# A change to a kernel

A Trainium2 kernel in raw Bass. Each change is traced through the code before it is run; then its result is given, and at the end why.

## The inputs

From the reference program:

~~~python
kernel_name = 'mk_gnn_resnorm_d4_gnn_r32_1eed57'
~~~

The reference program's inputs, by name, type and shape:

~~~text
x: float32 [50000, 128]
src: int32 [100000]
dst: int32 [100000]
L0_gnn_W1: float32 [128, 256]
L0_gnn_b1: float32 [256]
L0_gnn_W2: float32 [256, 128]
L0_gnn_b2: float32 [128]
L1_gnn_ws0: float32 [128, 256]
L1_gnn_wn0: float32 [128, 256]
L1_gnn_b0: float32 [256]
L1_gnn_ws1: float32 [256, 256]
L1_gnn_wn1: float32 [256, 256]
L1_gnn_b1: float32 [256]
L1_gnn_ws2: float32 [256, 128]
L1_gnn_wn2: float32 [256, 128]
L1_gnn_b2: float32 [128]
L2_gnn_W_msg: float32 [128, 128]
L2_gnn_b_msg: float32 [128]
L2_gnn_W_att: float32 [256, 1]
L2_gnn_b_att: float32 [1]
L2_gnn_W_ih: float32 [384, 128]
L2_gnn_b_ih: float32 [384]
L2_gnn_W_hh: float32 [384, 128]
L2_gnn_b_hh: float32 [384]
L2_gnn_gamma: float32 [128]
L2_gnn_beta: float32 [128]
L3_gnn_W_neigh: float32 [128, 128]
L3_gnn_b_neigh: float32 [128]
L3_gnn_W_self: float32 [128, 128]
L3_gnn_b_self: float32 [128]
~~~

## The kernel

This version passes the check below. Parts that the changes do not touch are left out, as marked.

~~~python
import math
from contextlib import ExitStack
import concourse.bass as bass
from concourse import mybir
F32 = mybir.dt.float32
F32R = mybir.dt.float32r
BF16 = mybir.dt.bfloat16
I32 = mybir.dt.int32
U32 = mybir.dt.uint32
ALU = mybir.AluOpType
ACT = mybir.ActivationFunctionType
AX_X = mybir.AxisListType.X
P = 128
# ... lines 14 to 16 left out
EDGES = 100000
BLK = 4
GRP = BLK * P
T = -(-NODES // GRP)
# ... lines 21 to 23 left out
SG = 4
SGN = SG * GRP
NSG = -(-T // SG)
KL = 5
K = 1 + SG * (KL - 1)
SLOTS = NSG * K
CELLS_ALL = NSG * SG * KL
BATCH = ((0, 5), (5, 9), (9, 13), (13, 17))
BATCHMAX = 5
SPARE = 80
EC = -(-EDGES // P)
TAIL = EDGES - (P - 1) * EC
FULL = EDGES // (P * P)
LEFT = EDGES - FULL * P * P
LEAD = 4
CW = 800
PER = GRP // P * 2
COLS = CW // PER
OFFS = 6
# ... lines 43 to 55 stand in the diff
PADV = 2000000
MW = D + 4
KEEP = 4
# ... lines 59 to 68 left out
LOW = [window(kl)[0] for kl in range(KL)]
WIDE = [window(kl)[1] - window(kl)[0] for kl in range(KL)]
WMAX = max(SG * SPARE, max(WIDE))
# ... lines 72 to 77 left out
def is_first(t, slots=2):
    return isinstance(t, int) and t < slots
# ... lines 80 to 83 left out
PASSED = []
def first_slot(c):
# ... lines 86 to 95 stand in the diff
        self.t = d if j is None else j * unroll + d
        self.u = d % 2
# ... lines 98 to 129 left out
def build_program(nc, x, src, dst, w1, b1, w2, b2, ws0, wn0, sb0, ws1, wn1, sb1, ws2, wn2, sb2,
# ... lines 131 to 133 left out
    def sb(name, shape, dt=F32):
        return top.enter_context(nc.sbuf_tensor(name, shape, dt))
# ... lines 136 to 154 left out
    deg_d = dram("deg_d", (T, GRP))
    dinv_d = dram("dinv_d", (T, GRP))
# ... lines 157 to 163 stand in the diff
    selfinv_n = sb("selfinv_n", [P, T * BLK])
    iota = sb("iota", [P, GRP])
    ident = sb("ident", [P, P])
    own = sb("own", [P, 1])
# ... lines 168 to 174 stand in the diff
    bn_a = sb("bn_a", [P, 1])
    bn_c = sb("bn_c", [P, 1])
# ... lines 177 to 201 left out
    bank = [top.enter_context(nc.psum_tensor(f"bank{i}", [P, 512], F32)) for i in range(8)]
    class Phase:
# ... lines 204 to 211 left out
        def pair(self, name, shape, dt=F32, n=2):
            return [self.tile(f"{name}{u}", shape, dt) for u in range(n)]
        def sem(self, name):
            self.own_sems.append(nc.alloc_semaphore(f"{self.name}_{name}"))
            return self.own_sems[-1]
        def sems(self, name, n=2):
            return [self.sem(f"{name}{u}") for u in range(n)]
# ... lines 219 to 243 left out
    def sort_and_scale():
        with ExitStack() as ctx:
            ph = Phase(ctx, "so")
            tmp, sem = ph.tile, ph.sem
            BL = FULL + 1
            si, di, ni = (tmp(n, [P, BL, P], I32) for n in ("src_i", "dst_i", "next_i"))
# ... lines 250 to 252 left out
            seen, total = tmp("seen", [P, 5]), tmp("total", [P, 5])
            ones, zeros = tmp("ones", [P, P]), tmp("zeros", [P, 512], BF16)
            below, corner = tmp("below", [P, P]), tmp("corner", [P, P])
            idxi = tmp("iota_i", [P, GRP], I32)
# ... lines 257 to 270 stand in the diff
            base = tmp("base", [P, COLS + 1])
# ... lines 272 to 278 stand in the diff
            parts = [tmp(f"parts{u}", [P, P, PACK], BF16) for u in range(PARTS)]
            filled, node, near = (tmp(n, [P, CELLS_ALL]) for n in ("filled", "node", "near"))
            spare = tmp("spare", [P, NSG])
            lows_i = node[:, :].bitcast(I32)
# ... lines 283 to 295 stand in the diff
            parted, started, ready = sem("parted"), sem("started"), sem("ready")
            picked, moved, judged, judgement = sem("picked"), sem("moved"), sem("judged"), sem("judgement")
# ... lines 298 to 300 left out
            loaded, scaled, stored = ph.sems("loaded", AHEAD), sem("scaled"), ph.sems("stored", AHEAD)
# ... lines 302 to 307 left out
            def spread(small):
                return small[:, 0:COLS].rearrange("p (j o) -> p j o", o=1).broadcast_to([P, COLS, PER])
            def by_group(tile):
                return tile[:, :].rearrange("p (t b) -> p t b", b=BLK)
# ... lines 312 to 344 stand in the diff
                    if t == T - 1:
                        sp.dma_start(xin[t % AHEAD][0:LASTP],
                                     x[(T - 1) * GRP:NODES, :].rearrange("(p b) f -> p (b f)", b=BLK))\
                          .then_inc(loaded[t % AHEAD], 16)
                    else:
                        sp.dma_start(xin[t % AHEAD], group_of(x[0:(T - 1) * GRP, :], t))\
                          .then_inc(loaded[t % AHEAD], 16)
                sp.wait_ge(padded, 2)
                many = FULL * P * P
                rest = LEFT // P
                for tile, e, off in ((si, src, 0), (di, dst, 0), (ni, dst, 1)):
# ... lines 356 to 360 left out
                    sp.dma_start(tile[rest:rest + 1, FULL, 0:LEFT - rest * P - off],
                                 e[off + many + rest * P:EDGES].rearrange("(o p) -> o p", o=1)).then_inc(got, 16)
                for t in range(FRESH):
                    load_rows(t)
                sp.wait_ge(padded, 4)
                for to, what in loads:
                    sp.dma_start(to, what, allow_slow_non_contiguous=True).then_inc(weighted, 16)
                sp.wait_ge(freed, 1)
                for t in range(FRESH, FRESH + SPENT):
                    load_rows(t)
                for t in range(T):
                    if t == JUDGED_AT:
                        sp.wait_ge(freed, 2)
# ... lines 374 to 376 left out
                    sp.dma_start(group_of(t_x0[0:NPAD, :], t), xin[t % AHEAD])\
                      .then_inc(stored[t % AHEAD], 16)
                    if 0 <= t - 2 < T - AHEAD:
                        sp.wait_ge(stored[(t - 2) % AHEAD], (t - 2) // AHEAD * 16 + 16)
                        load_rows(t - 2 + AHEAD)
                sp.wait_ge(copied, 2)
                sp.dma_start(dinv_d, rows[0]).then_inc(kept_d, 16)
                sp.dma_start(inv_d, rows[1]).then_inc(kept_d, 16)
                sp.wait_ge(kept_d, 32)
                sp.wait_ge(weighted, 16 * len(loads))
# ... lines 387 to 393 stand in the diff
                pe.wait_ge(marked, 1)
                for n in range(BL):
                    last = pe.transpose(bank[2 + n // 4][:, n % 4 * P:(n % 4 + 1) * P], coded[:, n, :], ident[:, :])
# ... lines 397 to 401 left out
                pe.wait_ge(kept, 4)
                for n in range(2):
                    pe.matmul(bank[2 + n][:, :], zeros[:, 0:P], zeros[:, :], start=True, stop=False,
                              skip_group_check=True)
                pe.wait_ge(parted, 1)
                pe.matmul(bank[0][:, 0:COLS], ones[:, :], part[:, :], start=True, stop=True).then_inc(started, 1)
                def shift_piece(i):
                    pe.wait_ge(cummed, i + 1)
                    a, b = PIECES[i]
                    pe.matmul(bank[1][:, a:b], below[:, :], cum[:, a + 1:b + 1, BLK - 1], start=True, stop=False,
                              skip_group_check=True)
                    pe.matmul(bank[1][:, a:b], corner[:, :], cum[:, a:b, BLK - 1], start=False, stop=True,
                              skip_group_check=True).then_inc(shifted, 1)
                for n in range(ROUNDS):
# ... lines 416 to 418 left out
                    for c0 in range(n * PACK, min(n * PACK + PACK, EC)):
                        to, off = max(first_slot(c0), 0), first_slot(c0)
                        while to < min(off + OFFS, CELLS_ALL):
# ... lines 422 to 428 left out
                            to = upto
                        to, off = max(first_cell(c0), 0), first_cell(c0)
                        while to < min(off + CELLS, T * BLK):
# ... lines 432 to 437 left out
                            to = upto
                    last.then_inc(moved, 1)
                    for i in range(len(PIECES)):
                        if n == LAST_ROUND[i]:
                            shift_piece(i)
                pe.wait_ge(judged, 1)
                pe.matmul(bank[0][:, 0:5], ones[:, :], seen[:, :], start=True, stop=True).then_inc(judgement, 1)
                pe.wait_ge(inverted, len(PIECES))
                for i, tile in enumerate((dinv_n, inv_n)):
                    for k in range(BLK):
                        last = pe.transpose(bank[2 + i][0:T, k * P:(k + 1) * P], by_group(tile)[:, :, k], ident[:, :])
                last.then_inc(flipped, 1)
# ... lines 450 to 457 stand in the diff
                    act.activation(root[:, a:b, :], root[:, a:b, :], ACT.Sqrt).then_inc(rooted, 1)
                take_root(0)
                for t in range(T):
                    for i, (a, b) in enumerate(PIECES):
                        if t == a:
                            act.wait_ge(inverted, i + 1)
                    act.wait_ge(loaded[t % AHEAD], t // AHEAD * 16 + 16)
                    for b in range(BLK):
                        f = slice(b * D, (b + 1) * D)
                        last = act.activation(xin[t % AHEAD][:, f], xin[t % AHEAD][:, f], ACT.Copy,
                                              scale=col(dinv_n, t * BLK + b))
# ... lines 469 to 473 left out
            def _(dve):
                steps = [0]
                def then(ins):
                    steps[0] += 1
                    ins.then_inc(chain, 1)
                    dve.wait_ge(chain, steps[0])
# ... lines 480 to 488 stand in the diff
                dve.memset(s_t[:, 0:LEAD], 0.0)
                dve.memset(start[:, :], 0.0)
# ... lines 491 to 508 stand in the diff
                then(dve.tensor_tensor(ends_, df_, nf_, ALU.not_equal))
# ... lines 510 to 527 stand in the diff
                dve.tensor_tensor(above[:, :], d[:, :], bound[:, :], ALU.is_ge)
                then(dve.tensor_copy(i1[:, :], d_t[:, :]))
                dve.wait_ge(started, 1)
                then(dve.tensor_copy(start[:, 1:COLS + 1], bank[0][:, 0:COLS]))
# ... lines 532 to 546 left out
                dve.tensor_scalar(i2[:, :], i1[:, :], 2, None, ALU.logical_shift_right)
                then(dve.tensor_tensor(b[:, :], b[:, :], over[:, :], ALU.mult))
                dve.tensor_scalar(i3[:, :], i1[:, :], BLK - 1, None, ALU.bitwise_and)
                then(dve.tensor_tensor(c[:, :], c[:, :], b[:, :], ALU.add))
# ... lines 551 to 557 stand in the diff
                dve.tensor_copy(a[:, :], i2[:, :])
                then(dve.tensor_scalar(i3[:, :], i3[:, :], P - 1, None, ALU.bitwise_and))
                dve.scalar_tensor_tensor(out=by_block(b), in0=by_block(above), scalar=float(KL),
# ... lines 561 to 566 left out
                then(dve.scalar_tensor_tensor(out=cell[:, :], in0=loop[:, :], scalar=FAR, in1=cell[:, :],
                                              op0=ALU.mult, op1=ALU.add))
                dve.wait_ge(kept, 4)
                then(dve.tensor_copy(i3[:, :], s_t[:, :]))
# ... lines 571 to 582 stand in the diff
                        .broadcast_to([P, n, m])
                def upward(n, m):
                    return iota[:, 0:m].rearrange("p (o i) -> p o i", o=1).broadcast_to([P, n, m])
                def lay_values(j):
                    if j >= 2:
                        dve.wait_ge(moved, (j - 1) * PIECE // PACK)
# ... lines 589 to 619 left out
                def invert_roots(i):
                    dve.wait_ge(rooted, i + 1)
                    t0, t1 = PIECES[i]
                    dve.reciprocal(by_group(dinv_n)[:, t0:t1, :], root[:, t0:t1, :]).then_inc(inverted, 1)
# ... lines 624 to 627 left out
                def judge_order():
# ... lines 629 to 634 left out
                    dve.memset(filled[:, 0:1], 0.0).then_inc(freed, 1)
                for n in range(ROUNDS):
# ... lines 637 to 643 left out
                    dve.tensor_tensor(parts[n % PARTS][:, :, 0:m],
                                      spot[:, LEAD + n * PACK:LEAD + n * PACK + m].rearrange("p (o c) -> p o c", o=1)
                                      .broadcast_to([P, P, m]), ramp[:, :, 0:m], ALU.is_equal).then_inc(picked, 1)
                    for i in range(len(PIECES) - 1):
# ... lines 648 to 651 left out
                        if n == LAST_ROUND[i] + (3 if i < 3 else 4):
# ... lines 653 to 665 stand in the diff
                                             in1=v[:, :, 2], op0=ALU.mult, op1=ALU.add)
# ... lines 667 to 705 left out
                dve.tensor_copy(general[:, :], total[:, 0:1])
# ... lines 707 to 716 stand in the diff
                dve.tensor_tensor(brz_c[:, :], bih_c[:, 0:2], bhh_c[:, 0:2], ALU.add)
                dve.tensor_tensor(b3_r[:, :, :], b3_r[:, :, :], b3b_r[:, :, :], ALU.add)
                then(dve.scalar_tensor_tensor(out=wsx_s[:, :], in0=wn_s[:, :], scalar=own[:, 0:1],
# ... lines 720 to 722 left out
                for i in range(2):
                    dve.tensor_copy(rows[i], bank[2 + i][0:T, :]).then_inc(copied, 1)
    class EdgeRows:
        def __init__(self, ph, table, width, split=False):
            self.table, self.width = table, width
            self.rings = 1 if split else 2
            self.rows = ph.tile("rows", [P, K + 1 if split else 2 * K, width])
# ... lines 730 to 732 left out
            self.onehot = ph.tile("onehot", [P, K + 1, WMAX], F32R if split else F32)
            self.index = ph.pair("index", [P, BATCHMAX], U32, n=2 * SG)
            self.indexed = ph.sem("index_copied")
            self.gathered = ph.sems("rows_gathered", 2 * SG)
            self.split = ph.sem("rows_hi")
            self.ready = ph.sem("rows_ready")
            self.summed = ph.sem("rows_summed")
        def place(self, q, k):
            if k == 0:
                return 0 if q.e < SG else BATCH[0][1]
            return k if k < BATCH[0][1] else k + 1
# ... lines 744 to 748 left out
        def aim(self, dve, q):
            if not is_first(q.t, self.rings * SG):
                if self.halves:
                    dve.wait_ge(self.ready, q.t - 3)
                else:
                    dve.wait_ge(self.summed, q.t - (4 if q.r == 0 else 7))
# ... lines 755 to 769 left out
        def free(self, eng, q):
            if not is_first(q.t, SG):
                eng.wait_ge(self.summed, q.t - 3)
        def take_hi(self, act, q):
# ... lines 774 to 776 left out
            act.activation(self.hi[:, a:b, :], self.rows[:, a:b, :], ACT.Copy).then_inc(self.split, 1)
# ... lines 778 to 793 left out
        def on_vector(self, dve, stages, ahead=None):
            ahead = ahead or (3 if self.halves else 4)
            aim = [(0, lambda q: self.aim(dve, q))]
            rest = [(ahead + lag, stage) for lag, stage in stages]
            over_groups(dve, aim + rest if self.halves else rest + aim)
# ... lines 799 to 805 stand in the diff
                    sources = [(self.rows, self.row(q, k))]
                    if self.halves:
# ... lines 808 to 814 stand in the diff
    class LayerNorm:
# ... lines 816 to 851 left out
        def normalise(self, act, q, to, z):
            act.wait_ge(self.scaled, q.t + 1)
            for b in range(BLK):
                last = act.activation(to[:, b * D:(b + 1) * D], z[:, b * D:(b + 1) * D], ACT.Identity,
                                      bias=self.shift[q.u][:, b:b + 1], scale=self.rstd[q.u][:, b:b + 1])
            last.then_inc(self.applied, 1)
    class PairedLayerNorm:
# ... lines 859 to 889 left out
        def root(self, act, q):
            if q.u == 1:
                act.wait_ge(self.varied, q.n + 1)
                act.activation(self.std[q.r // 2][:, :], self.spread[q.r // 2][:, :], ACT.Sqrt,
                               bias=ln_eps[:, 0:1], scale=1.0 / D).then_inc(self.rooted, 1)
# ... lines 895 to 906 left out
        def normalise(self, act, q, to, z):
            act.wait_ge(self.scaled, q.n + 1)
            two = q.r // 2
            for b in range(BLK):
                i = q.u * BLK + b
                last = act.activation(to[:, b * D:(b + 1) * D], z[:, b * D:(b + 1) * D], ACT.Identity,
                                      bias=self.shift[two][:, i:i + 1], scale=self.rstd[two][:, i:i + 1])
            last.then_inc(self.applied, 1)
    def load(sp, q, to, what, loaded, free=None, slots=2):
        if free is not None and not (isinstance(q.t, int) and q.t < slots):
            wait_for(sp, free, q.t - (slots - 1))
        sp.dma_start(to, what).then_inc(loaded, 16)
    def store(sp, q, to, what, made, stored):
        wait_for(sp, made, q.t + 1)
        sp.dma_start(to, what).then_inc(stored[q.d % len(stored)], 16)
    def all_stored(sp, *stored):
        for sems in stored:
            for u, sem in enumerate(sems):
                sp.wait_ge(sem, 16 * ((T + len(sems) - 1 - u) // len(sems)))
    def own_group(table, t):
        return group_of(table, t + way["rows"])
    def kept_slab(kept, q):
        return kept[:, bass.ds(q.use(KEEP) * GRP, GRP)]
    def nodes(tile):
# ... lines 931 to 936 stand in the diff
        with ExitStack() as ctx:
            ph = Phase(ctx, "gs")
            row, spot = ph.tile("row", [P, SLOTS], I32), ph.tile("spot", [P, 1], I32)
            spot_f = ph.tile("spot_f", [P, 1])
            made, link = ph.sem("made"), ph.sem("link")
# ... lines 942 to 945 left out
            def _(pool):
                pool.iota(by_slot(row)[:, :, 0:1], pattern=[[0, NSG], [0, 1]], base=0, channel_multiplier=1)\
                    .then_inc(made, 1)
                pool.iota(by_slot(row)[:, :, 1:K], pattern=[[SGN, NSG], [P, K - 1]], base=0,
                          channel_multiplier=1).then_inc(made, 1)
                pool.iota(spot[:, :], pattern=[[0, 1]], base=0, channel_multiplier=1).then_inc(made, 1)
# ... lines 952 to 966 left out
    def general_sums(table, width, kind="rows"):
        JUNK = NPAD + P
        sums = sums_by_width[width]
        with ExitStack() as ctx:
            ph = Phase(ctx, f"sums{len(summed_for)}")
            summed_for.append(table)
            si, di = ph.tile("src", [P, EC], I32), ph.tile("dst", [P, EC], I32)
# ... lines 974 to 976 left out
            zero, ones = ph.tile("zero", [P, BLK * width]), ph.tile("ones", [P, P])
# ... lines 978 to 981 left out
            rows, theirs = ph.tile("rows", [P, width]), ph.tile("theirs", [P, width])
            att = ph.tile("att", [P, 1])
            part = ph.tile("part", [P, width])
            degs = ph.tile("degs", [P, T, BLK])
            made, filled, got, link = ph.sem("made"), ph.sem("filled"), ph.sem("got"), ph.sem("link")
            spread, matched, gathered = ph.sem("spread"), ph.sem("matched"), ph.sem("gathered")
            aimed, weighed, summed = ph.sem("aimed"), ph.sem("weighed"), ph.sem("summed")
# ... lines 989 to 993 left out
            def _(sp):
# ... lines 995 to 1004 left out
                sp.dma_start(sums[NPAD:NPAD + P, 0:width], zero[:, 0:width]).then_inc(copied, 16)
                sp.dma_start(sums[JUNK:JUNK + P, 0:width], zero[:, 0:width]).then_inc(copied, 16)
# ... lines 1007 to 1020 left out
                else:
                    sp.wait_ge(copied, 16 * moves)
                    sp.dma_start(table[0:NPAD, :], sums[0:NPAD, 0:width]).then_inc(copied, 16)
# ... lines 1024 to 1081 left out
                    def then(ins):
                        at[0] += 1
                        ins.then_inc(link, 1)
                        dve.wait_ge(link, c * links + (3 + at[0]))
# ... lines 1086 to 1143 left out
                def then(ins):
                    steps[0] += 1
                    ins.then_inc(link, 1)
                    dve.wait_ge(link, steps[0])
# ... lines 1148 to 1484 left out
            kept, added, rested = ph.sem("kept"), ph.sem("added"), ph.sem("rested")
# ... lines 1486 to 1597 left out
    def sage_third():
        with ExitStack() as ctx:
# ... lines 1600 to 1663 left out
            def _(act):
                def catch(q):
                    act.wait_ge(e.summed, q.t + 1)
                    if not is_first(q.t):
                        act.wait_ge(flipped, q.t - 1)
                    act.activation(planes(agg[q.u]), nodes(bank[q.u]), ACT.Copy).then_inc(caught, 1)
                def weight(q):
# ... lines 1671 to 1673 left out
                    for b in range(BLK):
                        last = act.activation(scaled[q.u][:, b * D:(b + 1) * D],
                                              bank[2 + q.u][:, b * D:(b + 1) * D], ACT.Copy,
                                              scale=col(inv_n, q.t * BLK + b))
# ... lines 1678 to 1682 left out
                def hold(q):
# ... lines 1684 to 1687 left out
                    act.activation(xt[q.u][:, :], bank[4][:, :], ACT.Copy).then_inc(held, 1)
                def note(q):
# ... lines 1690 to 1692 left out
                    act.activation(hx[q.u][:, :], bank[5][:, :], ACT.Copy).then_inc(noted, 1)
# ... lines 1694 to 1696 left out
            def _(dve):
# ... lines 1698 to 1706 left out
                def bias(q):
# ... lines 1708 to 1720 left out
    def attend(kept):
        XS = 8
        with ExitStack() as ctx:
# ... lines 1724 to 1726 left out
            own_rows = ph.pair("own", [P, BLK * MW])
            asks, loaded_a = ph.pair("asks", [P, SGN]), ph.sems("loaded_a")
            logit, att = ph.pair("logit", [P, BLK]), ph.pair("att", [P, BLK])
# ... lines 1730 to 1752 stand in the diff
            @block.sync
            def _(sp):
                def load_asks(q):
                    s = q.d % XS
                    if q.r == 0:
                        if not is_first(q.t, XS):
                            wait_for(sp, opens, q.t - SG)
                        whole = not (isinstance(q.t, int) and q.t >= T // SG * SG)
                        n = SGN if whole else SGN // 2
                        sp.dma_start(asks[s // SG][:, 0:n],
                                     asks_d.rearrange("t f -> (t f)")[bass.ds(q.t * GRP, n)]
                                     .rearrange("(o f) -> o f", o=1).broadcast_to([P, n]))\
                          .then_inc(loaded_a[s // SG], 16)
# ... lines 1766 to 1775 left out
            def _(pe):
                def sums(q):
                    e.fetched(pe, q)
# ... lines 1779 to 1790 stand in the diff
                    if not is_first(q.t):
                        pe.wait_ge(opened, q.t - 1)
                    xq = x2[q.d % XS]
                    for g in range(2):
                        f = slice(g * P, (g + 1) * P)
                        to = bank[GATES[q.u][g]]
# ... lines 1797 to 1805 left out
            def _(act):
                def open_(q):
                    e.arrived(act, q)
                    act.wait_ge(loaded_a[q.d % XS // SG], q.use(XS) * 16 + 16)
                    e.free(act, q)
                    for k in range(*BATCH[q.r]):
# ... lines 1812 to 1820 left out
                        last = act.activation(hot, ask, ACT.Sigmoid, bias=e.rows[:, e.row(q, k), D:D + 1])
                    last.then_inc(opens, 1)
                def weigh(q):
# ... lines 1824 to 1829 stand in the diff
                        last = act.activation(mine[q.u][:, b, :], own_rows[q.u][:, b * MW:b * MW + D],
                                              ACT.Copy, scale=att[q.u][:, b:b + 1])
                    last.then_inc(mailed, 1)
                def hold(q):
                    act.wait_ge(e.summed, q.t + 1)
                    if not is_first(q.t):
                        act.wait_ge(joined, q.t - 1)
                    act.activation(planes(agg[q.u]), nodes(bank[q.u]), ACT.Copy).then_inc(agged, 1)
# ... lines 1838 to 1851 left out
            def _(dve):
                def choose(q):
                    dve.wait_ge(opens, q.t + 1)
# ... lines 1855 to 1860 left out
                def look(q):
                    dve.wait_ge(loaded_m[q.u], q.n * 16 + 16)
                    if not is_first(q.t):
                        dve.wait_ge(weighed, q.t - 1)
# ... lines 1865 to 1875 left out
                       .then_inc(mixed, 1)
# ... lines 1877 to 1884 stand in the diff
                    dve.tensor_tensor(new, new, zg[q.u][:, :], ALU.mult)\
# ... lines 1886 to 1897 left out
    def batch_normed(kept):
        XS = 8
        with ExitStack() as ctx:
# ... lines 1901 to 1904 left out
            loaded_h, loaded_x = ph.sems("loaded_h", XS), ph.sems("loaded_x", XS)
            scaled, turned, stored = ph.sem("scaled"), ph.sem("turned"), ph.sems("stored", 4)
# ... lines 1907 to 1921 left out
            def _(act):
                def apply(q):
                    if not is_first(q.t, 4):
                        act.wait_ge(stored[q.r], q.m * 16)
# ... lines 1926 to 1930 left out
            def _(pe):
                def join(q):
# ... lines 1933 to 1937 left out
                    for b in range(BLK):
                        f = slice(b * P, (b + 1) * P)
                        pe.matmul(bank[s][:, f], y[q.r][:, f], ident[:, :], start=True, stop=False,
                                  skip_group_check=True)
# ... lines 1942 to 1982 left out
            stored = ph.sems("stored")
# ... lines 1984 to 2055 left out
    with top:
# ... lines 2057 to 2071 left out
        with nc.sbuf_tensor("kept", [P, -(-T // KEEP) * GRP], F32) as kept:
# ... lines 2073 to 2099 left out
~~~

## The check

Each version is built for the chip and then run in the instruction-level simulator with its race detector on. The run must end, and the outputs must be finite and agree with the reference within bounds. A version can fail by a data race, a semaphore race, a deadlock, NaN or inf, wrong values, a read of memory that it has not written, or a refusal by the build. The simulator fills memory that was never written with NaN and refuses most reads of bytes that still belong to an earlier tile.

## Change 1, to the kernel above

~~~diff
--- before.py
+++ after.py
@@ -43,13 +43,13 @@
 CELLS = 2 * BLK
 PACK = 16
 PIECE = 8 * PACK
-AHEAD = 29
-FRESH = 10
-SPENT = 12
+AHEAD = 30
+FRESH = 9
+SPENT = 14
 FAR = 1e6
 MID = 195
-JUDGE_ROUND = 2
-JUDGED_AT = 3
+JUDGE_ROUND = 7
+JUDGED_AT = 12
 PARTS = 3
 SELF = 1 << 22
 NOWHERE = 1 << 20
@@ -86,10 +86,10 @@
     return (KL * c >> 3) - 3
 def first_cell(c):
     return 4 * ((c + 20) >> 3) - 12
-PIECES = ((0, 6), (6, 14), (14, 24), (24, 36), (36, 50), (50, 64), (64, 82), (82, T))
+PIECES = ((0, 6), (6, 14), (14, 24), (24, 36), (36, 50), (50, 64), (64, 80), (80, 92), (92, T))
 LAST_ROUND = [next(n for n in range(EC) if all(first_cell(c) >= b * BLK for c in range((n + 1) * PACK, EC)))
               for _, b in PIECES]
-ROOT_AT = (None, 5, 13, 23, 34, 47, 61, 76)
+ROOT_AT = (None, 5, 13, 23, 34, 47, 61, 77, 90)
 class Turn:
     def __init__(self, j, unroll, d):
         self.j, self.unroll, self.d = j, unroll, d
@@ -157,7 +157,6 @@
     inv_d = dram("inv_d", (T, GRP))
     idx = sb("idx", [P, SLOTS], U32)
     dcol = sb("dcol", [P, SLOTS])
-    dsg = sb("dsg", [P, SLOTS])
     dinv_n = sb("dinv_n", [P, T * BLK])
     dinv2_n = sb("dinv2_n", [P, T * BLK])
     inv_n = sb("inv_n", [P, T * BLK])
@@ -168,7 +167,6 @@
     general = sb("general", [P, 1], I32)
     own1 = sb("own1", [P, 1])
     id_own1 = sb("id_own1", [P, P])
-    id_own = sb("id_own", [P, P])
     bn_acc = sb("bn_acc", [P, T + BLK - 1, 6])
     bn_mv = sb("bn_mv", [P, 2])
     ln_eps = sb("ln_eps", [P, 1])
@@ -257,14 +255,13 @@
             shift_i = tmp("shift_i", [P, PER], I32)
             e_f, bound, shift = tmp("edge_f", [P, CW]), tmp("bound", [P, CW]), tmp("shift", [P, PER])
             since = tmp("since", [P, CW])
-            far_iota = tmp("far_iota", [P, CELLS])
+            far_iota, plus = tmp("far_iota", [P, CELLS]), tmp("plus", [P, 1])
             low, width, apart = tmp("low", [P, KL]), tmp("width", [P, KL]), tmp("apart", [P, SG])
             s_t, d_t = tmp("src_t", [P, CW]), tmp("dst_t", [P, CW])
             loop, d, rank = tmp("loop", [P, CW]), tmp("d", [P, CW]), tmp("rank", [P, CW])
             i1, i2, i3 = (tmp(f"int{i}", [P, CW], I32) for i in range(3))
             e_i, bound_i, since_i = i1, i2, i3
             a, b, c = (tmp(f"a{i}", [P, CW]) for i in range(3))
-            high_i, rest_i = c[:, :].bitcast(I32), tmp("rest_i", [P, CW], I32)
             above, over = tmp("above", [P, CW]), tmp("over", [P, CW])
             part, start = tmp("part", [P, COLS]), tmp("start", [P, COLS + 2])
             here, more, step = (tmp(n, [P, COLS]) for n in ("here", "more", "step"))
@@ -272,7 +269,8 @@
             cell = tmp("cell", [P, CW])
             slot = e_f
             spot, ramp = tmp("spot", [P, CW], BF16), tmp("ramp", [P, P, PACK], BF16)
-            pack, pack_e = [s_t, tmp("pack", [P, CW])], rest_i[:, :].bitcast(F32)
+            pack, pack_e = [tmp(f"pack{n}", [P, CW]) for n in range(2)], tmp("pack_e", [P, CW])
+            high_i, rest_i = (t[:, :].bitcast(I32) for t in (c, pack[1]))
             hot, lit = tmp("hot", [P, PIECE, OFFS]), tmp("lit", [P, PIECE, CELLS])
             value = [tmp(f"value{u}", [P, PIECE, OFFS, 2]) for u in range(2)]
             count = [tmp(f"count{u}", [P, PIECE, CELLS]) for u in range(2)]
@@ -283,13 +281,13 @@
             cum = tmp("cum", [P, T + 1, BLK])
             deg, root = tmp("deg", [P, T, BLK]), tmp("root", [P, T, BLK])
             rows = [t[:, :, :, :].rearrange("p c o f -> p (c o f)")[0:T, 0:GRP] for t in value]
-            spent = [t[:, 0:GRP] for t in (d, rank, a, b, c, above, over, loop, bound, since)] +\
+            spent = [t[:, 0:GRP] for t in (d, rank, a, b, c, above, over, loop, bound, since, s_t, d_t)] +\
                     [t[:, 0:GRP].bitcast(F32) for t in (i1, i2)]
             told = [t[:, :, :].rearrange("p b i -> p (b i)")[:, 0:GRP] for t in (sf, df, nf, ends)] +\
                    [t[:, :, :].rearrange("p b i -> p (b i)")[:, 0:GRP].bitcast(F32) for t in (si, di, ni)]
             xin = [tmp(f"x{u}", [P, GRP])[:, :] for u in range(FRESH)] + spent + told
             assert len(spent) == SPENT and len(xin) == AHEAD
-            freed = sem("freed")
+            freed, drawn, sourced = sem("freed"), sem("drawn"), sem("sourced")
             made, padded, got, weighted = sem("made"), sem("padded"), sem("got"), sem("weights")
             chain, cast, marked = sem("chain"), sem("cast"), sem("marked")
             turned, kept, zeroed = sem("turned"), sem("kept"), sem("zeroed")
@@ -312,33 +310,33 @@
             @block.gpsimd
             def _(pool):
                 pool.iota(idxi[:, :], pattern=[[1, GRP]], base=0, channel_multiplier=0).then_inc(made, 1)
-                pool.iota(e_i[:, :], pattern=[[P, CW]], base=-LEAD * P, channel_multiplier=1).then_inc(made, 1)
-                pool.iota(bound_i[:, :].rearrange("p (j i) -> p j i", i=PER), pattern=[[GRP, COLS], [0, PER]],
-                          base=0, channel_multiplier=0).then_inc(made, 1)
                 pool.iota(shift_i[:, :], pattern=[[KL, PER]], base=24 - KL * LEAD, channel_multiplier=0)\
                     .then_inc(made, 1)
-                pool.iota(since_i[:, :].rearrange("p (j i) -> p j i", i=PER), pattern=[[GRP, COLS], [P, PER]],
-                          base=1 - GRP, channel_multiplier=1).then_inc(made, 1)
-                pool.iota(high_i.rearrange("p (k i) -> p k i", i=4), pattern=[[2, CW // 4], [0, 4]],
-                          base=-2 - MID, channel_multiplier=0).then_inc(made, 1)
-                pool.iota(rest_i[:, :].rearrange("p (k i) -> p k i", i=4), pattern=[[0, CW // 4], [P, 4]],
-                          base=-256, channel_multiplier=1).then_inc(made, 1)
-                pool.iota(lows_i.rearrange("p (g k) -> p g k", k=KL), pattern=[[GRP, CELLS_ALL // KL], [0, KL]],
-                          base=256, channel_multiplier=0).then_inc(made, 1)
                 pool.memset(zeros[:, :], 0.0).then_inc(made, 1)
                 pool.memset(ident[:, :], 0.0).then_inc(made, 1)
                 pool.memset(below[:, :], 0.0).then_inc(made, 1)
                 pool.memset(corner[:, :], 0.0).then_inc(made, 1)
-                for k in range(KL):
-                    pool.memset(low[:, k:k + 1], float(LOW[k])).then_inc(made, 1)
-                    pool.memset(width[:, k:k + 1], float(WIDE[k])).then_inc(made, 1)
-                for r in range(SG):
-                    pool.memset(apart[:, r:r + 1], float(SPARE * r + 1)).then_inc(made, 1)
-                pool.wait_ge(made, 12 + 2 * KL + SG)
+                pool.wait_ge(made, 6)
                 for tile, base in ((ident, 0), (below, 1), (corner, 1 - P)):
                     pool.affine_select(out=tile[:, :], in_=tile[:, :], compare_op=ALU.not_equal, fill=1.0,
                                        base=base, pattern=[[-1, P]], channel_multiplier=1).then_inc(made, 1)
-            MADE = 15 + 2 * KL + SG
+                pool.iota(bound_i[:, :].rearrange("p (j i) -> p j i", i=PER), pattern=[[GRP, COLS], [0, PER]],
+                          base=256, channel_multiplier=0).then_inc(made, 1)
+                pool.iota(since_i[:, :].rearrange("p (j i) -> p j i", i=PER), pattern=[[GRP, COLS], [P, PER]],
+                          base=1 - GRP, channel_multiplier=1).then_inc(made, 1)
+                pool.iota(e_i[:, :], pattern=[[P, CW]], base=256 - LEAD * P, channel_multiplier=1).then_inc(made, 1)
+                pool.iota(high_i.rearrange("p (k i) -> p k i", i=4), pattern=[[2, CW // 4], [0, 4]],
+                          base=-2 - MID, channel_multiplier=0).then_inc(drawn, 1)
+                pool.iota(rest_i.rearrange("p (k i) -> p k i", i=4), pattern=[[0, CW // 4], [P, 4]],
+                          base=-256, channel_multiplier=1).then_inc(drawn, 1)
+                for k in range(KL):
+                    pool.memset(low[:, k:k + 1], float(LOW[k])).then_inc(drawn, 1)
+                    pool.memset(width[:, k:k + 1], float(WIDE[k])).then_inc(drawn, 1)
+                for r in range(SG):
+                    pool.memset(apart[:, r:r + 1], float(SPARE * r + 1)).then_inc(drawn, 1)
+                pool.iota(lows_i.rearrange("p (g k) -> p g k", k=KL), pattern=[[GRP, CELLS_ALL // KL], [0, KL]],
+                          base=256, channel_multiplier=0).then_inc(drawn, 1)
+            MADE, DRAWN = 12, 3 + 2 * KL + SG
             @block.sync
             def _(sp):
                 def load_rows(t):
@@ -387,7 +385,7 @@
                 all_stored(sp, stored)
             @block.tensor
             def _(pe):
-                pe.wait_ge(made, MADE)
+                pe.wait_ge(made, 9)
                 for n in range(4):
                     pe.matmul(bank[4 + n][:, :], zeros[:, 0:P], zeros[:, :], start=True, stop=False,
                               skip_group_check=True)
@@ -450,8 +448,10 @@
             @block.scalar
             def _(act):
                 act.wait_ge(turned, 2)
-                act.activation(s_t[:, LEAD:LEAD + 512], bank[0][:, :], ACT.Copy).then_inc(kept, 1)
-                act.activation(s_t[:, LEAD + 512:CW], bank[1][:, 0:CW - LEAD - 512], ACT.Copy).then_inc(kept, 1)
+                act.activation(s_t[:, LEAD:LEAD + 512], bank[0][:, :], ACT.Identity, bias=plus[:, 0:1],
+                               scale=ones[:, 0:1]).then_inc(kept, 1)
+                act.activation(s_t[:, LEAD + 512:CW], bank[1][:, 0:CW - LEAD - 512], ACT.Identity,
+                               bias=plus[:, 0:1], scale=ones[:, 0:1]).then_inc(kept, 1)
                 def take_root(i):
                     act.wait_ge(counted, i + 1)
                     a, b = PIECES[i]
@@ -480,9 +480,11 @@
                 flat = [t[:, :, :].rearrange("p b i -> p (b i)") for t in (si, di, ni, sf, df, nf, ends)]
                 si_, di_, ni_, sf_, df_, nf_, ends_ = flat
                 coded_, scrap_ = (t.rearrange("p b i -> p (b i)") for t in (coded, scrap))
-                dve.memset(si_, 0)
-                dve.memset(di_, PADV).then_inc(padded, 1)
-                dve.memset(ni_, PADV).then_inc(padded, 1)
+                def halves(tile):
+                    return tile[:, :].bitcast(BF16).rearrange("p (e h) -> p e h", h=2)
+                dve.memset(si[:, FULL, :], 0)
+                dve.memset(di[:, FULL, :], PADV).then_inc(padded, 1)
+                dve.memset(ni[:, FULL, :], PADV).then_inc(padded, 1)
                 dve.memset(wm_s[:, :], 0.0).then_inc(padded, 1)
                 dve.memset(bm_r[:, :, :], 0.0).then_inc(padded, 1)
                 dve.memset(d_t[:, 0:LEAD], float(PADV))
@@ -491,18 +493,16 @@
                 dve.memset(base[:, :], 0.0)
                 dve.memset(cum[:, 0:1, :], -257.0 - 256.0 * MID)
                 dve.memset(ln_eps[:, :], LN_EPS)
+                dve.memset(plus[:, :], 256.0)
                 then(dve.memset(ones[:, :], 1.0))
-                dve.wait_ge(made, MADE)
+                dve.wait_ge(made, 2)
                 dve.tensor_copy(iota[:, :], idxi[:, :])
-                dve.tensor_copy(e_f[:, :], e_i[:, :])
-                dve.tensor_copy(bound[:, :], bound_i[:, :])
                 then(dve.tensor_scalar(shift_i[:, :], shift_i[:, :], 3, None, ALU.logical_shift_right))
-                dve.tensor_copy(since[:, :], since_i[:, :])
+                dve.tensor_copy(ramp[:, :, :], iota[:, 0:P].rearrange("p (i o) -> p i o", o=1)
+                                .broadcast_to([P, P, PACK]))
                 then(dve.tensor_copy(shift[:, :], shift_i[:, :]))
                 dve.tensor_scalar(far_iota[:, :], iota[:, 0:CELLS], FAR, None, ALU.add)
                 then(dve.tensor_scalar(shift[:, :], shift[:, :], -1.0, 1.0, ALU.mult, ALU.add))
-                dve.tensor_copy(ramp[:, :, :], iota[:, 0:P].rearrange("p (i o) -> p i o", o=1)
-                                .broadcast_to([P, P, PACK]))
                 dve.wait_ge(got, 16 * 9)
                 dve.tensor_copy(df_, di_)
                 then(dve.tensor_copy(nf_, ni_))
@@ -510,18 +510,21 @@
                 dve.scalar_tensor_tensor(out=coded_, in0=ends_, scalar=float(SELF), in1=df_,
                                          op0=ALU.mult, op1=ALU.add).then_inc(marked, 1)
                 dve.tensor_copy(sf_, si_).then_inc(cast, 1)
-                dve.tensor_copy(a[:, :], high_i)
-                then(dve.tensor_copy(b[:, :], rest_i[:, :]))
-                then(dve.tensor_scalar(i2[:, :], b[:, :].bitcast(I32), 16, None, ALU.logical_shift_right))
-                then(dve.tensor_tensor(rest_i[:, :], i2[:, :], a[:, :].bitcast(I32), ALU.bitwise_or))
+                dve.wait_ge(made, MADE)
+                dve.tensor_copy(bound[:, :], bound_i[:, :])
+                dve.tensor_copy(since[:, :], since_i[:, :])
+                then(dve.tensor_copy(e_f[:, :], e_i[:, :]))
                 dve.wait_ge(turned, 1)
-                dve.tensor_copy(d_t[:, LEAD:LEAD + 512], bank[2][:, :]).then_inc(kept, 1)
-                then(dve.tensor_copy(d_t[:, LEAD + 512:CW], bank[3][:, 0:CW - LEAD - 512]))
+                dve.tensor_scalar(d_t[:, LEAD:LEAD + 512], bank[2][:, :], 256.0, None, ALU.add).then_inc(kept, 1)
+                then(dve.tensor_scalar(d_t[:, LEAD + 512:CW], bank[3][:, 0:CW - LEAD - 512], 256.0, None, ALU.add))
                 dve.tensor_scalar(loop[:, :], d_t[:, :], float(SELF), None, ALU.is_ge).then_inc(kept, 1)
                 then(dve.scalar_tensor_tensor(out=a[:, :], in0=d_t[:, :], scalar=float(1 - SELF), in1=bound[:, :],
                                               op0=ALU.add, op1=ALU.is_equal))
                 then(dve.tensor_tensor(a[:, :], a[:, :], since[:, :], ALU.mult))
                 dve.tensor_reduce(part[:, :], by_block(a), AX_X, ALU.add).then_inc(parted, 1)
+                dve.wait_ge(drawn, 2)
+                dve.tensor_copy(halves(pack_e)[:, :, 1], high_i)
+                dve.tensor_copy(halves(pack_e)[:, :, 0], rest_i)
                 dve.tensor_tensor(rank[:, :], e_f[:, :], d_t[:, :], ALU.subtract)
                 then(dve.scalar_tensor_tensor(out=d[:, :], in0=loop[:, :], scalar=-float(SELF), in1=d_t[:, :],
                                               op0=ALU.mult, op1=ALU.add))
@@ -551,7 +554,7 @@
                 dve.tensor_copy(a[:, :], i2[:, :])
                 then(dve.tensor_copy(d[:, :], i3[:, :]))
                 dve.tensor_copy(i2[:, :], c[:, :])
-                then(dve.scalar_tensor_tensor(out=b[:, :], in0=a[:, :], scalar=float(SELF // BLK), in1=c[:, :],
+                then(dve.scalar_tensor_tensor(out=b[:, :], in0=a[:, :], scalar=float((SELF + 256) // BLK), in1=c[:, :],
                                               op0=ALU.subtract, op1=ALU.max))
                 dve.tensor_scalar(i2[:, :], i2[:, :], 7, None, ALU.arith_shift_right)
                 then(dve.tensor_copy(i3[:, :], b[:, :]))
@@ -571,12 +574,8 @@
                 for n, numbers in enumerate((i3, i1)):
                     dve.tensor_scalar(i2[:, :], numbers[:, :], 8, None, ALU.logical_shift_right)
                     then(dve.tensor_scalar(numbers[:, :], numbers[:, :], 255, None, ALU.bitwise_and))
-                    dve.tensor_copy(a[:, :], i2[:, :])
-                    then(dve.tensor_copy(b[:, :], numbers[:, :]))
-                    dve.tensor_scalar(a[:, :], a[:, :], 1.0, None, ALU.add)
-                    then(dve.tensor_scalar(i2[:, :], b[:, :].bitcast(I32), 16, None, ALU.logical_shift_right))
-                    then(dve.tensor_tensor(pack[n][:, :].bitcast(I32), i2[:, :], a[:, :].bitcast(I32),
-                                           ALU.bitwise_or))
+                    dve.tensor_copy(halves(pack[n])[:, :, 1], i2[:, :])
+                    then(dve.tensor_copy(halves(pack[n])[:, :, 0], numbers[:, :]))
                 dve.memset(filled[:, 0:1], 0.0).then_inc(freed, 1)
                 def cols(tile, c0, n, m):
                     return tile[:, LEAD + c0:LEAD + c0 + n].rearrange("p (c o) -> p c o", o=1)\
@@ -653,13 +652,16 @@
                             invert_roots(i)
                 add_ranks(len(PIECES) - 1)
                 count_nodes(len(PIECES) - 1)
+                invert_roots(len(PIECES) - 2)
                 lows = lit[:, :, :].rearrange("p c o -> p (c o)")[:, 0:CELLS_ALL]
+                dve.wait_ge(drawn, DRAWN)
                 then(dve.tensor_copy(lows, lows_i))
                 then(dve.tensor_tensor(by_slot(lows), by_slot(lows), table(low), ALU.add))
                 sums = [t[:, :, :, :].rearrange("p c o f -> p (c o f)")[:, 0:3 * 4 * P] for t in value]
                 for n in range(4):
                     last = dve.tensor_copy(sums[n // 3][:, n % 3 * 4 * P:(n % 3 + 1) * 4 * P], bank[4 + n][:, :])
                 then(last)
+                invert_roots(len(PIECES) - 1)
                 for what, lo, hi in ((sums[0], 0, 3 * P), (sums[1], 3 * P, CELLS_ALL)):
                     v = what[:, 0:(hi - lo) * 4].rearrange("p (s f) -> p s f", f=4)
                     dve.scalar_tensor_tensor(out=near[:, lo:hi], in0=v[:, :, 3], scalar=256.0,
@@ -707,10 +709,8 @@
                 then(dve.tensor_scalar(own[:, :], total[:, 0:1], -1.0, 1.0, ALU.mult, ALU.add))
                 then(dve.tensor_scalar(own1[:, :], own[:, :], 1.0, None, ALU.add))
                 dve.tensor_scalar(id_own1[:, :], ident[:, :], own1[:, 0:1], None, ALU.mult)
-                dve.tensor_scalar(id_own[:, :], ident[:, :], own[:, 0:1], None, ALU.mult)
                 then(dve.reciprocal(by_group(inv_n), deg[:, :, :]))
                 dve.tensor_scalar(selfinv_n[:, :], inv_n[:, :], own[:, 0:1], None, ALU.mult)
-                invert_roots(len(PIECES) - 1)
                 dve.wait_ge(inverted, len(PIECES))
                 dve.tensor_scalar(dinv2_n[:, :], dinv_n[:, :], own1[:, 0:1], None, ALU.mult)
                 dve.wait_ge(weighted, 16 * len(loads))
@@ -799,7 +799,7 @@
         def fetched(self, pe, q):
             self.arrived(pe, q)
             pe.wait_ge(self.ready, q.t + 1)
-        def sum_by_feature(self, pe, q, banks, close=True):
+        def sum_by_feature(self, pe, q, banks, open_=True, close=True):
             todo = pieces(q.r)
             for h, to in enumerate(banks):
                 for i, (k, a, b, off) in enumerate(todo):
@@ -808,7 +808,8 @@
                         sources = [(self.hi, self.row(q, k)), (self.lo, self.row(q, k))]
                     for s, (part, at) in enumerate(sources):
                         last = pe.matmul(to[:, a:b], part[:, at, h * P:(h + 1) * P],
-                                         self.onehot[:, self.place(q, k), off:off + b - a], start=(i + s == 0),
+                                         self.onehot[:, self.place(q, k), off:off + b - a],
+                                         start=(open_ and i + s == 0),
                                          stop=(close and i + 1 == len(todo) and s + 1 == len(sources)),
                                          skip_group_check=True)
             return last
@@ -931,6 +932,10 @@
         return tile[:, :].rearrange("f (p b) -> f b p", b=BLK)
     def planes(tile):
         return tile[:, :].rearrange("f (b p) -> f b p", b=BLK)
+    def turn_into(pe, to, rows):
+        for b in range(BLK):
+            pe.matmul(nodes(to)[:, b, :], rows(b), ident[:, :], start=(b == 0), stop=False, is_transpose=True,
+                      skip_group_check=True)
     def row_of(a, t):
         return a[bass.ds(t, 1), :].broadcast_to([P, GRP])
     def general_slots():
@@ -1730,23 +1735,23 @@
             mine = ph.pair("mine", [P, BLK, D])
             agg = ph.pair("agg", [P, GRP])
             r, zg, mix, ng = (ph.pair(n, [P, GRP]) for n in ("r", "z", "mix", "n"))
-            hn = ph.pair("hn", [P, GRP])
+            hn = ph.pair("hn", [P, GRP], n=KEEP - 1)
             loaded_x, loaded_m = ph.sems("loaded_x", XS), ph.sems("loaded_m")
-            opens, weighed = ph.sem("opens"), ph.sem("weighed")
+            opens, weighed, kept_own = ph.sem("opens"), ph.sem("weighed"), ph.sem("kept_own")
             gated, mailed, agged = ph.sem("gated"), ph.sem("mailed"), ph.sem("agged")
             crossed, opened, mixed, tanhed = ph.sem("crossed"), ph.sem("opened"), ph.sem("mixed"), ph.sem("tanhed")
             hx, loaded_h = ph.pair("hx", [P, GRP], n=4), ph.sems("loaded_h", 4)
             joined = ph.sem("joined")
             GATES = ((3, 4), (2, 7))
             link, link3, moved = ph.sem("link"), ph.sem("link3"), ph.sem("moved")
-            stored = ph.sems("stored")
+            stored = ph.sems("stored", KEEP)
             block = ctx.enter_context(nc.Block())
             def width_of(q, k):
                 if k == 0 and isinstance(q.t, int) and q.t >= T // SG * SG:
                     return SPARE * (T % SG)
                 return wide(k)
             def new_h(q):
-                return kept_slab(kept, q) if q.d % KEEP == 0 else hn[q.u][:, :]
+                return kept_slab(kept, q) if q.r == 0 else hn[q.r - 1][:, :]
             @block.gpsimd
             def _(pool):
                 e.fetch(pool)
@@ -1779,12 +1784,8 @@
                     pe.wait_ge(mailed, q.t + 1)
                     if not is_first(q.t):
                         pe.wait_ge(agged, q.t - 1)
-                    e.sum_by_feature(pe, q, [bank[q.u]], close=False)
-                    for b in range(BLK):
-                        last = pe.matmul(nodes(bank[q.u])[:, b, :], mine[q.u][:, b, :],
-                                         id_own[:, :], start=False, stop=(b == BLK - 1),
-                                         skip_group_check=True)
-                    last.then_inc(e.summed, 1)
+                    turn_into(pe, bank[q.u], lambda b: mine[q.u][:, b, :])
+                    e.sum_by_feature(pe, q, [bank[q.u]], open_=False).then_inc(e.summed, 1)
                 def gates(q):
                     pe.wait_ge(agged, q.t + 1)
                     pe.wait_ge(loaded_x[q.d % XS], q.use(XS) * 16 + 16)
@@ -1824,6 +1825,8 @@
                     act.wait_ge(gated, q.t + 1)
                     act.activation(att[q.u][:, :], logit[q.u][:, :], ACT.Sigmoid).then_inc(weighed, 1)
                     act.wait_ge(weighed, q.t + 1)
+                    act.activation(att[q.u][:, :], att[q.u][:, :], ACT.Copy, scale=own[:, 0:1]).then_inc(kept_own, 1)
+                    act.wait_ge(kept_own, q.t + 1)
                     if not is_first(q.t):
                         act.wait_ge(e.summed, q.t - 1)
                     for b in range(BLK):
@@ -1877,8 +1880,8 @@
                 def move(q):
                     new = new_h(q)
                     dve.wait_ge(tanhed, q.t + 1)
-                    if not is_first(q.t):
-                        dve.wait_ge(stored[q.u], q.n * 16)
+                    if q.r != 0 and not is_first(q.t, KEEP):
+                        dve.wait_ge(stored[q.r], q.m * 16)
                     dve.tensor_tensor(new, x2[q.d % XS][:, :], ng[q.u][:, :], ALU.subtract)\
                        .then_inc(link3, 1)
                     dve.wait_ge(link3, q.t * 2 + 1)
~~~

### Trace

1. Hunks in order.
- Constants: `AHEAD` 30, `FRESH` 9, `SPENT` 14, `JUDGE_ROUND` 7, `JUDGED_AT` 12.
- `PIECES` grows from eight to nine, and `ROOT_AT` with it.
- Tiles `dsg` and `id_own` go.
- Sort phase: `plus` is new; `pack`, `pack_e`, `rest_i` get other storage; `spent` gains `s_t`, `d_t`; semaphores `drawn`, `sourced` appear.
- Pool start-up is reordered, with `made` up to 12 and `drawn` up to `DRAWN`.
- PE waits for `made` 9.
- ACT evacuates banks 0 and 1 with bias 256.
- DVE: smaller memsets, `made` 2, +256 offsets, half-word packing, one moved and one new `invert_roots`.
- `sum_by_feature` gets `open_`; `turn_into` is new.
- `attend`: three `hn`, four `stored`, `kept_own`, transposes into `bank[q.u]`.

2. Ring arithmetic. `spent` holds 10 names, `s_t`, `d_t`, and two int tiles: 14. `told` holds 4+3 = 7. 9+14+7 = 30, so the assert holds. Each slice is 512 of 800 columns or of 7·128 = 896.

3. Could a load overwrite `s_t` or `d_t` early? Those slots load after `sp.wait_ge(freed, 1)`. DVE raises `freed` after both pack passes, after `tensor_copy(i3, s_t)` and the printed `d_t` reads. The new `pack[0]` is its own tile, so `s_t` is no longer live later. ACT's writes are ordered through `kept` 4. The printed later stage reads `spot` and `ramp`; the bodies in 589-619 are left out.

4. Can `JUDGED_AT` 12 with `JUDGE_ROUND` 7 hang? SP at t = 12 has stored 0..11, which needs pieces 0 and 1 inverted. EC = 782, and COLS = 100. For piece 0, 24 cells need c >= 52, so LAST_ROUND is 3 and the inversion comes at round 6. Piece 1 needs c >= 116: LAST_ROUND 7, inversion at round 10. The judge at round 7 waits for no store; its PE half comes after the rounds, as does the `judged` wait there. Slots 23..29 are first used by ACT at t = 23. Until then rooting needs only t = 5 and t = 13, which are fresh or spent slots. No cycle.

5. Nine pieces. Piece 6 (b = 80) needs c >= 644: round 40, inverted at 44. Piece 7 (b = 92) needs c >= 740: round 46, and 46+4 = 50 exceeds the last round, 48. The new `invert_roots(len(PIECES) - 2)` after the loop supplies it. Add and count for piece 7 sit in lines 648-651, left out; their rounds cannot be read. Piece 8 is inverted after the PSUM copies. ACT reaches `ROOT_AT` 77 inside piece 6, needing `inverted` 7, and 90 inside piece 7, needing `inverted` 8. Both come earlier on DVE, and `count_nodes` for the last piece precedes the second. The final wait for `len(PIECES)` still counts nine increments.

6. Pool counts. Two iotas and four memsets give 6; three `affine_select` give 9; three iotas give 12 = `MADE`. `drawn`: 2, then 10, 4 and 1 make 17 = 3+10+4. DVE's `made` 2 covers `idxi` and `shift_i`; PE's 9 covers `zeros`, `ident`, `below`, `corner`. All increments come from Pool, whose queue the Trainium skill calls strict FIFO. The skill warns that Q7 cores need a wait between dependent Pool instructions; `pool.wait_ge(made, 6)` stands before the selects.

7. Do Pool's `high_i` and `rest_i` collide with DVE? They are `c` and `pack[1]`. The printed DVE code first touches them after `dve.wait_ge(drawn, 2)`; `c` is overwritten in later arithmetic and `pack[1]` in the last pack pass. `i1`..`i3` are read only after `made` 12, and the last copy is chained before `i1` is rewritten. `low`, `width`, `apart` and `lows_i` are covered by `DRAWN`, before the printed reads.

8. Half-word packing. Column h = 1 is the upper half of each word. `high_i` runs from -197 to 201 and `rest_i` from -256 to 255, integers that bf16 holds exactly. The low bytes are at most 255. Where the upper value is one that bf16 holds exactly, the former shift-and-or built the same word. Both copies write SBUF, so the PSUM narrow-write rule is not involved. The packs into `pack[0]` and `pack[1]` each end in a `then`.

9. Does +256 balance? `e_f` starts at 256 - 512, so `e_f - d_t` cancels. `bound` starts at 256, so `d >= bound` and the equality with `1 - SELF` stay. The quotient by 4 gains 64, and the new scalar `(SELF + 256) // BLK` removes it. Bits 0 and 1 are untouched. The upper byte gains 1, replacing the removed `a + 1`. PADV+256 is below 4194304, and all sums below 2^24 are exact. Lead columns keep 0 and PADV, but values are laid from `LEAD + c0`. Lines 532-546 and 561-566 are left out.

10. ACT's `plus` and `ones` are set by DVE before `marked`; PE waits for `marked` before `turned`; ACT waits for `turned` 2. Ordered. `ramp` reads `iota` after a chained step.

11. The memsets now cover only block FULL = 6. LEFT = 1696 leaves 13 rows and 32 elements. Blocks 0..5 must come from the loads at 356-360; the nine-load wait fits three loads per tile, and the offset-one load still has 1695 elements after them, so six full blocks exist in DRAM. Padding is still set before `padded` 2.

12. Attend sums. PE waits for `mailed` and `agged`, then `turn_into` issues four fp32 transposes with `start=(b == 0)`. Do they leave the accumulation state that `open_=False` needs? The Trainium skill says the first flag clears the bank's bits and an fp32 transpose sets its own. The strided outputs b, b+4, ... cover 4·128 = 512 columns, so every later matmul adds. The never-accumulates warning is for 1- and 2-byte elements; `mine` and `ident` are F32. The last selection matmul closes and raises `summed`.

13. `own` moves into `att`: Copy with a [P,1] scale, then a wait for `kept_own` t+1 before `mine` uses it. One increment per group matches. Multiplying by 0 or 1 before or after is the same product.

14. `hn` ring. r = 1, 2, 3 uses `hn[0..2]`, reused four groups later. At t = 5, r = 1, m = 1 waits for `stored[1]` >= 16, which is the store of t = 1. r = 0 writes a separate `kept` slab each time, so no store need be awaited. `all_stored` takes any list length.

15. Space: sort adds about 3200 and drops 2048, 1700 and 512 bytes; attend adds 2048 against the removed 2212. Neither grows. Hidden readers of `dsg` or `id_own` are not printed.

16. The riskiest access is the accumulation onto transposed data in `bank[q.u]`; the `start=(b == 0)` line with full 512-column cover closes it. Next is piece 7's late inversion, closed by the explicit call. A pass is forecast, with the left-out lines as remaining doubt.

Verdict before the run: it passes the check (chance of passing: 77 in 100).

### Result

The version failed with a data race.

~~~text
RaceCondition: Single-core race (core 0)
WRITE(inv_n) without proper synchronization with prior op READ(inv_n) which is PE instruction #1641, but this WRITE is only synchronized with PE instructions through #1636.
Prior Instruction I-2298 :  PE Matmult out=[dt.float32@bank3_set:[[512, 98], [1, 128]]] in=[dt.float32@ident_set:[[128, 128], [1, 128]], dt.float32@inv_n_set:[[392, 128], [4, 98]]] start_tensor_calc=True stop_tensor_calc=True is_transpose=True tile_size=(128, 128) tile_position=(0, 0) 
Current Instruction I-3306 : DVE Reciprocal out=[dt.float32@inv_n_set:[[392, 128], [1, 392]]] in=[dt.float32@so_deg_set:[[392, 128], [1, 392]]]  update:S[so_chain]++1
~~~

## Trying a fix

The message sets PE's transpose I-2298, which reads `inv_n` into bank 3, against DVE's later `then(dve.reciprocal(by_group(inv_n), deg[:, :, :]))`, I-3306. PE guards its `dinv_n` and `inv_n` transposes with `pe.wait_ge(inverted, len(PIECES))`. Before the change, DVE raised the last `inverted` after the chained reciprocal, so that count also announced `inv_n`. The change moved `invert_roots(len(PIECES) - 1)` up, just after the PSUM copies: nine increments can now arrive before the reciprocal has written `inv_n`. DVE is synchronised with PE only through #1636, and the read is #1641, after four `dinv_n` transposes. PE needs a signal of its own raised after the reciprocal. `sourced` is allocated and unused at every printed place; the `selfinv_n` instruction follows the chained reciprocal and can raise it. This keeps the early inversion.

~~~diff
--- before.py
+++ after.py
@@ -442,4 +442,5 @@
                 pe.matmul(bank[0][:, 0:5], ones[:, :], seen[:, :], start=True, stop=True).then_inc(judgement, 1)
                 pe.wait_ge(inverted, len(PIECES))
+                pe.wait_ge(sourced, 1)
                 for i, tile in enumerate((dinv_n, inv_n)):
                     for k in range(BLK):
@@ -711,5 +712,5 @@
                 dve.tensor_scalar(id_own1[:, :], ident[:, :], own1[:, 0:1], None, ALU.mult)
                 then(dve.reciprocal(by_group(inv_n), deg[:, :, :]))
-                dve.tensor_scalar(selfinv_n[:, :], inv_n[:, :], own[:, 0:1], None, ALU.mult)
+                dve.tensor_scalar(selfinv_n[:, :], inv_n[:, :], own[:, 0:1], None, ALU.mult).then_inc(sourced, 1)
                 dve.wait_ge(inverted, len(PIECES))
                 dve.tensor_scalar(dinv2_n[:, :], dinv_n[:, :], own1[:, 0:1], None, ALU.mult)
~~~

The increment comes from an instruction issued after DVE has waited for the reciprocal, so PE's transposes follow the finished `inv_n`. PE has already given `judgement` before this wait, and DVE likely needs `flipped` only after it, so no cycle is expected. No tile or semaphore is added. The remaining risk is a second fault hidden so far: the left-out users of the sort tiles, or the new transposes and the `hn` ring in `attend`. Chance of passing: 83 in 100.

The patched version passed the check.

The pass confirms that `sourced` orders the reciprocal before PE's transposes; it does not prove each other hunk alone, and the patched version was not run on a chip. The patch cures the fault and keeps the early inversion. It orders slightly more than the fault needs: PE's `dinv_n` transposes now wait for `sourced` too, though the nine inversions alone cover them; only the `inv_n` transposes need the new wait. That DVE needs `flipped` later was a guess at left-out lines.

## Why change 1 failed

The deciding rule is from the code: a semaphore vouches only for what finished before its increment. Before the change, program order on DVE, together with the wait inside `then`, put the reciprocal ahead of the last increment, the eighth with eight pieces, so a count meant for `dinv_n` protected `inv_n` too.

A chip would be harmed: the Trainium skill says engines synchronize only through semaphores, so PE could transpose stale `inv_n` toward `rows[1]` and `inv_d`.

The trace in hindsight. Step 5 stopped short at "The final wait for `len(PIECES)` still counts nine increments." The count is right, but the step did not ask whether the moved increment still published the same data. It checked the new place of the last `invert_roots` only against ACT's waits and the number of increments.

The printed PE loop `for i, tile in enumerate((dinv_n, inv_n))` reads a second tile, and the last hunk of the sort phase shows the call removed from after the reciprocal into `inv_n`. Setting those beside each other shows that no wait before the transposes covers `inv_n`.

Step 16 then ranked the attend accumulation as the riskiest access and never listed this one. The round numbers recounted, 3, 7, 40 and 46 with last round 48, are right; so are the nine increments and the 30 ring slots.

To carry over. When a change moves an instruction that raises a semaphore to an earlier place, list every read and write that relies on a wait on that semaphore and check that the accesses it must follow still finish before the new place of the increment, or that another wait covers them; a matching count does not show this.
